# A change to a kernel

A Trainium2 kernel in raw Bass. Each change is traced through the code before it is run; then its result is given, and at the end why.

## The inputs

From the reference program:

~~~python
kernel_name = 'mk_flamingo_gated_d1_seqx_r4_f5d648'
~~~

The reference program's inputs, by name, type and shape:

~~~text
x: float32 [4, 512, 256]
ctx_2048: float32 [4, 512, 512]
g_xattn: float32 [1]
g_ffn: float32 [1]
L0_xattn_w_qkv: float32 [768, 256]
L0_xattn_w_proj: float32 [256, 256]
L0_xattn_b_proj: float32 [256]
L0_ffn_router_w: float32 [256, 8]
L0_ffn_w1: float32 [8, 256, 1024]
L0_ffn_w2: float32 [8, 1024, 256]
L0_ffn_bias: float32 [1, 1, 256]
~~~

## The kernel

This version passes the check below. Parts that the changes do not touch are left out, as marked.

~~~python
from contextlib import ExitStack
import concourse.bass as bass
from concourse import mybir
ALU = mybir.AluOpType
ACT = mybir.ActivationFunctionType
F32 = mybir.dt.float32
F32R = mybir.dt.float32r
BF16 = mybir.dt.bfloat16
U32 = mybir.dt.uint32
I32 = mybir.dt.int32
AX_X = mybir.AxisListType.X
P = 128
B, T, C = 4, 512, 256
H, D = 16, 16
TC = 512
NKEY = TC + T
KT = NKEY // P
QT = T // P
G, HG = 4, 4
NGROUP = B * G
E, F, TOPK = 8, 1024, 2
NTOK = B * T
CAP = NTOK // E
SLOTS = TOPK * CAP
NSLOT = E * SLOTS
ROW = C + TOPK + 1
NPART = 3
PAIRS = [(0, 0), (0, 1), (0, 2), (1, 0), (1, 1), (2, 0)]
KROWS = len(PAIRS) * D
AROWS = KROWS + NPART
EPS = 1e-5
ROOT_SEED = 1597463007.0
NEWTON = 3
NORM_LINKS = 6 + 3 * NEWTON
NOBODY = 1 << 20
DROPPED = 1 << 16
SLOTS_PER_GROUP = 16
STEPS = NGROUP * SLOTS_PER_GROUP
PERIOD = G * SLOTS_PER_GROUP
LEAD = 24
TURN = PERIOD - LEAD
NP = 4
def steps_at(c):
    s, p, g = c % SLOTS_PER_GROUP, c % PERIOD, c // SLOTS_PER_GROUP
    behind = 1 <= g <= NGROUP
    if behind and s == 1:
        yield "copy_out", g - 1
    if c < STEPS:
        yield "scores", c
    if 2 <= c <= STEPS and s % 2 == 0:
        yield "values", (s // 2 - 1) % KT
    if s % 2 and c + LEAD < STEPS:
        yield "max", c + LEAD - 1
        yield "max", c + LEAD
    if behind and s == 1 and g + 3 < NGROUP:
        yield "load", g + 3
    if s == 2 and g >= 3 and g + 1 < NGROUP:
        yield "set_v", g + 1
    if behind and s == 5:
        yield "turn_out", g - 1
    if s == 10 and g + 1 < NGROUP:
        yield "turn_max", g + 1
    for name in ROUTE_AT.get(p, []) if c >= PERIOD else []:
        yield name, c // PERIOD - 1
ROUTE_AT = {7: ["attn_t0"], 8: ["attn_t1"], 12: ["proj0"], 14: ["proj1"], 15: ["norm2"],
            23: ["x1_t0"], 24: ["x1_t1"], 29: ["router"], 31: ["top2"], 34: ["ranks"], 37: ["scatter"]}
SHARED = ("turn_out", "turn_max", "attn_t0", "attn_t1", "proj0", "proj1", "x1_t0", "x1_t1", "router",
          "ranks")
TURNS = 2 * G + 8
class Tally:
    def __init__(self):
        self.n, self.reg, self.per = 0, None, 0
    def step(self, m=1):
        self.n += m
    def at(self, d=0):
        return self.n + d if self.reg is None else self.reg * self.per + (self.n + d)
    def begin(self, reg, per):
        self.reg, self.per, self.n0 = reg, per, self.n
    def end(self, turns):
        assert self.n - self.n0 == self.per, (self.n - self.n0, self.per)
        self.n, self.reg = self.n0 + self.per * turns, None
def build(nc, x_in, ctx_kT, ctx_v, g_x, g_f, w_qkvT, w_projT, b_proj, router_w, w1, w2, bias, out):
    stack = ExitStack()
    phase1 = ExitStack()
    phase2 = ExitStack()
    def sb(name, shape, dt, where=stack):
        return where.enter_context(nc.sbuf_tensor(name, shape, dt))
    def sem(name):
        return stack.enter_context(nc.semaphore(name))
    with stack:
# ... lines 91 to 99 left out
        bias_row = sb("bias_row", [P, C], F32)
        x_sb = sb("x_sb", [P, B * QT, C], F32)
        w1_raw = [sb("w1_raw0", [P, 2, F], F32)]
        w2_raw = [sb("w2_raw0", [P, F // P, C], F32)]
        stats = sb("stats", [P, QT, 6], F32)
        meanvar = sb("meanvar", [P, QT, 2], F32)
        rstd = sb("rstd", [P, QT], F32)
        var = sb("var", [P, QT], F32)
        held_p = sb("held_p", [P, 10], F32)
        held = sb("held", [P, 2], F32)
        root_t = sb("root_t", [P, QT], F32)
        v_stash = sb("v_stash", [P, 2, B, QT, C], F32, phase1)
        v_ones = sb("v_ones", [P, KT, H, 2 * D], F32, phase1)
        q6 = sb("q6", [P, H, T], BF16, phase1)
        k6 = sb("k6", [P, H, NKEY], BF16, phase1)
        o_t = sb("o_t", [P, T], F32, phase1)
        o_nat = sb("o_nat", [P, QT, C], F32, phase1)
        o_natT = sb("o_natT", [P, 2, T], F32, phase1)
        w_p = sb("w_p", [P, 2, C], F32, phase1)
        w_r = sb("w_r", [P, 2, E], F32, phase1)
        xd = sb("xd", [P, QT, ROW], F32, phase1)
        x1T = sb("x1T", [P, 2, T], F32, phase1)
        rden = sb("rden", [P, QT, HG], F32, phase1)
# ... lines 123 to 142 left out
        empty = sb("empty", [P, ROW], F32, phase1)
        with ExitStack() as early:
            xn = sb("xn", [P, QT, C], F32, early)
            xnT = sb("xnT", [P, 2, T], F32, early)
            w_qkv = sb("w_qkv", [P, 2, 3 * C], F32, early)
            qk = sb("qk", [P, 4, T], F32, early)
            ctxk = sb("ctxk", [P, 2, T], F32, early)
        pexp = [sb(f"pexp{i}", [P, HG, T], F32, phase1) for i in range(NP)]
        phase1.close()
        w1_raw.append(sb("w1_raw1", [P, 2, F], F32, phase2))
        w2_raw.append(sb("w2_raw1", [P, F // P, C], F32, phase2))
        xe = [sb(f"xe{i}", [P, SLOTS // P, ROW], F32, phase2) for i in range(2)]
        tok_u = [sb(f"tok_u{i}", [P, SLOTS // P], U32, phase2) for i in range(2)]
        xeT = [sb(f"xeT_{h}", [P, 2, SLOTS], F32R, phase2) for h in ("hi", "lo")]
        w1_p = [[sb(f"w1_{h}{i}", [P, 2, F], F32R, phase2) for h in ("hi", "lo")] for i in range(2)]
        w2_p = [[sb(f"w2_{h}{i}", [P, F // P, C], F32R, phase2) for h in ("hi", "lo")] for i in range(2)]
        hid = sb("hid", [P, 4, SLOTS], F32, phase2)
        hid_p = [sb(f"hid_{h}", [P, F // P, SLOTS], F32R, phase2) for h in ("hi", "lo")]
        y_sb = [sb(f"y_sb{i}", [P, SLOTS // P, C], F32, phase2) for i in range(2)]
        phase2.close()
        ps = stack.enter_context(nc.psum_tensor("ps", [P, 8, 512], F32))
        q_dram = nc.dram_tensor("q_parts", (B, NPART, C, T), BF16, kind="Internal").ap()
        k_dram = nc.dram_tensor("k_parts", (B, NPART, C, NKEY), BF16, kind="Internal").ap()
        slot_dram = nc.dram_tensor("slot_rows", (NSLOT, ROW), F32, kind="Internal").ap()
# ... lines 167 to 180 left out
        st_ready, exp_done = sem("scores_ready"), sem("exp_done")
        pv_done, o_copied = sem("pv_done"), sem("o_copied")
        v_set = sem("v_set")
        misc_ready, misc_free = sem("misc_ready"), sem("misc_free")
        shift_done = sem("shift_parts_done")
        x1_done, xd_done = sem("x1_done"), sem("xd_done")
        lexp_done, hot_done, slot_done = sem("lexp_done"), sem("hot_done"), sem("slot_done")
        res_done, res_out, scattered = sem("residual_done"), sem("residual_stored"), sem("scattered")
        w_raw_in = [sem(f"w_raw_in{i}") for i in range(2)]
        xe_in = [sem(f"xe_in{i}") for i in range(2)]
        xeT_ready, xeT_done = sem("xeT_ready"), sem("xeT_done")
        w_cut = sem("w_cut")
        h_ready, h_out, hid_done = sem("h_ready"), sem("h_out"), sem("hid_done")
        hhi_done, y_ready, y_done = sem("hhi_done"), sem("y_ready"), sem("y_done")
        tok_done, added, rows_added = sem("tok_done"), sem("added"), sem("rows_added")
        xd_free = sem("xd_free")
        def bank(i, n=1):
            return ps[:, i, :] if n == 1 else ps[:, i:i + n, :]
        MISC = bank(7)
        SPE = SLOTS // P
        FT = F // P
        def run_steps(eng, steps, tallies, turn=TURN):
            steps(0, turn)
            with eng.Fori(0, B - 1) as i:
                for t, per in tallies:
                    t.begin(i, per)
                steps(turn, turn + PERIOD, i)
                for t, per in tallies:
                    t.end(B - 1)
            steps(turn + PERIOD * (B - 1), STEPS + PERIOD)
        block = stack.enter_context(nc.Block())
        @block.sync
        def _(sp):
            sp.sem_inc(parts_out, 6 * 16)
            sp.dma_start(gates[:, 0:1], g_x.broadcast_to([P, 1])).then_inc(gate_in, 16)
            sp.dma_start(gates[:, 1:2], g_f.broadcast_to([P, 1])).then_inc(gate_in, 16)
            sp.dma_start(x_sb[:, :, :], x_in.rearrange("(t p) c -> p t c", p=P)).then_inc(x_in_s, 16)
            sp.dma_start(w_qkv[:, :, :], w_qkvT.rearrange("(k p) n -> p k n", p=P)).then_inc(w_in, 16)
            sp.dma_start(b_row[:, :], b_proj.broadcast_to([P, C])).then_inc(consts_in, 16)
            sp.dma_start(bias_row[:, :], bias.broadcast_to([P, C])).then_inc(consts_in, 16)
            sp.dma_start(w_p[:, :, :], w_projT.rearrange("(k p) n -> p k n", p=P)).then_inc(consts_in, 16)
            sp.dma_start(w_r[:, :, :], router_w.rearrange("(k p) n -> p k n", p=P)).then_inc(consts_in, 16)
# ... lines 223 to 227 left out
            with sp.Fori(0, B) as b:
# ... lines 229 to 236 left out
                for i in range(NPART):
                    sp.dma_start(q_dram[bass.ds(b, 1), i].rearrange("a (m p) t -> p (a m) t", p=P),
                                 parts[:, i, 0:2, :]).then_inc(parts_out, 16)
                    sp.dma_start(k_dram[bass.ds(b, 1), i, :, TC:NKEY].rearrange("a (m p) t -> p (a m) t", p=P),
                                 parts[:, i, 2:4, :]).then_inc(parts_out, 16)
            def load_weights(e, k):
                sp.dma_start(w1_raw[k][:, :, :], w1[bass.ds(e, 1)].rearrange("a (k p) f -> p (a k) f", p=P)) \
                    .then_inc(w_raw_in[k], 16)
                sp.dma_start(w2_raw[k][:, :, :], w2[bass.ds(e, 1)].rearrange("a (k p) c -> p (a k) c", p=P)) \
                    .then_inc(w_raw_in[k], 16)
            def load_rows(e, k):
                sp.dma_start(xe[k][:, :, :], slot_dram[bass.ds(e * SLOTS, SLOTS), :]
                             .rearrange("(s p) c -> p s c", p=P)).then_inc(xe_in[k], 16)
            def load_group(b, g):
                for r, (pq, pk) in enumerate(PAIRS):
                    sp.dma_start(q6[r * D:(r + 1) * D, HG * g:HG * (g + 1), :],
                                 q_dram[bass.ds(b, 1), pq, HG * D * g:HG * D * (g + 1), :]
                                 .rearrange("a (h d) t -> d (a h) t", d=D)).then_inc(qk_in[g], 16)
                    sp.dma_start(k6[r * D:(r + 1) * D, HG * g:HG * (g + 1), :],
                                 k_dram[bass.ds(b, 1), pk, HG * D * g:HG * D * (g + 1), :]
                                 .rearrange("a (h d) t -> d (a h) t", d=D)).then_inc(qk_in[g], 16)
# ... lines 258 to 267 left out
            def shift_rows(g):
                shifts.step()
                sp.wait_ge(shift_done, shifts.at())
                for i in range(NPART):
                    sp.dma_start(q6[KROWS + i:KROWS + i + 1, HG * g:HG * (g + 1), :]
                                 .rearrange("o h (q t) -> o (h q) t", t=P),
                                 neg_parts[:, i, :]).then_inc(shift_in[g], 16)
            def steps(c0, c1, i=0):
                for c in range(c0, c1):
                    for what, n in steps_at(c):
                        if what == "scores":
                            st.step(2)
                        elif what == "load":
                            sp.wait_ge(st_ready, st.at(-4))
                            load_group(i + n // G, n % G)
                        elif what == "turn_max":
                            shift_rows(n % G)
            shift_rows(0)
            run_steps(sp, steps, [(st, 2 * PERIOD), (shifts, G)], turn=2)
            sp.wait_ge(pv_done, NGROUP * KT)
            sp.wait_ge(scattered, B * QT * TOPK * 16)
            sp.wait_ge(res_out, B * 16)
            load_rows(0, 0)
            load_weights(1, 1)
            load_rows(1, 1)
            def reload(n, k):
                sp.wait_ge(w_cut, n + 1)
                load_weights(n + 2, k)
                sp.wait_ge(y_done, (n + 1) * SPE + 2)
                load_rows(n + 2, k)
            with sp.Fori(0, (E - 2) // 2) as j:
                reload(j * 2, 0)
                reload(j * 2 + 1, 1)
            sp.wait_ge(added, E * SPE * 16)
        @block.gpsimd
        def _(pool):
            link_n = Tally()
            def link(ins):
                ins.then_inc(chain_p, 1)
                link_n.step()
                pool.wait_ge(chain_p, link_n.at())
            def touch(k):
                return pool.tensor_tensor(held_p[:, k:k + 1], held_p[:, 9:10], held_p[:, 9:10], ALU.mult)
            def hold(k):
                touch(k).then_inc(chain_p, 1)
                link_n.step()
            def copy(dst, src):
                names = {2: "p (a) -> p a", 3: "p (a b) -> p a b", 4: "p (a b c) -> p a b c"}[len(src.shape)]
                units = {k: 1 for k in "abc"[:len(src.shape) - 2]}
                one = held_p[0:src.shape[0], 9:10].rearrange(names, **units)
                return pool.tensor_tensor(dst, src, one.to_broadcast(list(src.shape)), ALU.mult)
            def spread(row, n):
                return row[:, :].rearrange("p (o c) -> p o c", o=1).to_broadcast([P, n, C])
            pool.sem_inc(cparts_done, 1)
# ... lines 322 to 338 left out
            link(pool.memset(empty[:, :], 0.0))
            pool.memset(empty[:, C + TOPK:ROW], float(NOBODY)).then_inc(empty_done, 1)
            def batch(b):
                pool.wait_ge(ctxk_in, (b + 1) * 16)
                pool.wait_ge(cparts_out, (b + 1) * (3 * 16))
                link(copy(c_parts[:, 0], ctxk[:, :, :]))
                link(pool.tensor_tensor(ctxk[:, :, :], ctxk[:, :, :], c_parts[:, 0], ALU.subtract))
                link(copy(c_parts[:, 1], ctxk[:, :, :]))
                pool.tensor_tensor(c_parts[:, 2], ctxk[:, :, :], c_parts[:, 1], ALU.subtract) \
                    .then_inc(cparts_done, 1)
# ... lines 349 to 357 left out
            def set_v(b, g):
                for half in range(2):
                    ins = copy(
                        v_ones[:, half * QT:(half + 1) * QT, HG * g:HG * (g + 1), 0:D],
                        v_stash[:, half, bass.ds(b, 1), :, HG * D * g:HG * D * (g + 1)]
                        .rearrange("p o t (h d) -> p (o t) h d", d=D))
                ins.then_inc(v_set, 1)
            for g in range(G):
                set_v(0, g)
            def cut_max():
                pool.wait_ge(misc_free, turn.at())
                link(copy(neg_parts[:, 0, :], neg_m[:, :]))
                link(pool.tensor_tensor(neg_m[:, :], neg_m[:, :], neg_parts[:, 0, :], ALU.subtract))
                link(copy(neg_parts[:, 1, :], neg_m[:, :]))
                pool.tensor_tensor(neg_parts[:, 2, :], neg_m[:, :], neg_parts[:, 1, :], ALU.subtract) \
                    .then_inc(shift_done, 1)
            turn.step()
            cut_max()
            pool.wait_ge(gates_done, 1)
            pool.wait_ge(consts_in, 4 * 16)
            pool.tensor_scalar(bias_row[:, :], bias_row[:, :], tanh_g[:, 1:2], None, ALU.mult)
            link(pool.tensor_scalar(b_row[:, :], b_row[:, :], tanh_g[:, 0:1], None, ALU.mult))
            pool.wait_ge(xn_done, B)
            pool.tensor_tensor(x_sb[:, :, :], x_sb[:, :, :], spread(b_row, B * QT), ALU.add).then_inc(xb_done, 1)
            def steps(c0, c1, i=0):
                for c in range(c0, c1):
                    for what, n in steps_at(c):
                        if what in SHARED:
                            turn.step()
                        if what == "values":
                            pv.step()
                        elif what == "set_v":
                            pool.wait_ge(pv_done, pv.at(-1 - 2 * KT))
                            set_v(i + n // G, n % G)
                        elif what == "turn_max":
                            pool.wait_ge(shift_in[(n - 1) % G], (i + ((n - 1) // G + 1)) * (16 * NPART))
                            cut_max()
                        elif what == "scatter":
                            rt.step()
                            pool.wait_ge(xd_done, rt.at())
                            rows = x_sb[:, bass.ds(i * QT + n * QT, QT), :]
                            pool.tensor_tensor(rows, rows, spread(bias_row, QT), ALU.add).then_inc(res_done, 1)
                            pool.wait_ge(empty_out, 16)
                            pool.wait_ge(slot_done, rt.at())
                            hold(0)
                            for t in range(QT):
                                for k in range(TOPK):
                                    pool.indirect_dma_start(
                                        out=slot_dram, out_offset=bass.IndirectOffsetOnAxis(
                                            ap=slot_u[:, t, k:k + 1], axis=0),
                                        in_=xd[:, t, :], in_offset=None,
                                        bounds_check=NSLOT - 1, oob_is_err=False).then_inc(scattered, 16)
                            pool.wait_ge(res_done, rt.at())
                            hold(1)
                            pool.dma_start(out[bass.ds(i * T + n * T, T), :].rearrange("(q p) c -> p q c", p=P),
                                           rows).then_inc(res_out, 16)
                            pool.wait_ge(scattered, rt.at() * (QT * TOPK * 16))
                            touch(2).then_inc(xd_free, 1)
            run_steps(pool, steps, [(pv, G * KT), (turn, TURNS), (rt, 1), (link_n, 3 * G + 2)])
            def add_rows(n, k):
                pool.wait_ge(tok_done, n + 1)
                link(touch(8))
                for s in range(SPE):
                    pool.wait_ge(y_done, n * SPE + (s + 3))
                    hold(3 + s)
                    pool.indirect_dma_start(
                        out=out, out_offset=bass.IndirectOffsetOnAxis(ap=tok_u[k][:, s:s + 1], axis=0),
                        in_=y_sb[k][:, s, :], in_offset=None, bounds_check=NTOK - 1, oob_is_err=False,
                        compute_op=ALU.add).then_inc(added, 16)
                pool.wait_ge(added, n * (SPE * 16) + SPE * 16)
                touch(7).then_inc(rows_added, 1)
            pool.wait_ge(res_out, B * 16)
            with pool.Fori(0, E // 2) as j:
                link_n.begin(j, 2 * (SPE + 1))
                add_rows(j * 2, 0)
                add_rows(j * 2 + 1, 1)
                link_n.end(E // 2)
        @block.scalar
        def _(act):
            act.sem_inc(qkv_out, 6)
            act.sem_inc(xnT_done, 2)
            act.sem_inc(h_out, 4)
            act.wait_ge(gate_in, 32)
            act.activation(tanh_g[:, :], gates[:, :], ACT.Tanh).then_inc(gates_done, 1)
            with act.Fori(0, B) as b:
                for k in range(2):
                    act.wait_ge(xnT_ready, b * 2 + (k + 1))
                    act.activation(xnT[:, k, :], bank(k), ACT.Copy).then_inc(xnT_done, 1)
                act.wait_ge(parts_done, b + 1)
                for m in range(4):
# ... lines 448 to 450 left out
                for j in range(2):
                    act.wait_ge(qkv_ready, b * 6 + (5 + j))
                    act.activation(v_stash[:, 1, bass.ds(b, 1), 2 * j:2 * j + 2, :].rearrange("p o t c -> p (o t c)"),
                                   bank(6 + j), ACT.Copy).then_inc(qkv_out, 1)
            st, kt_n, turn, oc, rt, tmax = (Tally() for _ in range(6))
            def evict(dst, scale=1.0, src=MISC):
                turn.step()
                act.wait_ge(misc_ready, turn.at())
                return act.activation(dst, src, ACT.Copy, scale=scale).then_inc(misc_free, 1)
            def turn_max():
                tmax.step()
                evict(neg_m[:, :], -1.0, MISC[0:SLOTS_PER_GROUP, 0:P])
            def steps(c0, c1, i=0):
                for c in range(c0, c1):
                    for what, n in steps_at(c):
                        if what == "scores":
                            kt, pair = c % SLOTS_PER_GROUP // 2, c % 2
                            buf = pexp[kt % NP]
                            if pair == 0:
                                kt_n.step()
                                if c >= 2 * NP:
                                    act.wait_ge(pv_done, kt_n.at(-NP))
                            for j in range(2):
                                st.step()
                                act.wait_ge(st_ready, st.at())
                                act.activation(buf[:, 2 * pair + j, :], bank(4 + j), ACT.Exp).then_inc(exp_done, 1)
                        elif what == "copy_out":
                            oc.step()
                            act.wait_ge(pv_done, oc.at() * KT)
                            act.wait_ge(misc_ready, turn.at())
                            act.activation(o_t[:, :], bank(6), ACT.Copy).then_inc(o_copied, 1)
                        elif what == "turn_max":
                            act.wait_ge(shift_done, tmax.at())
                            turn_max()
                        elif what in ("attn_t0", "attn_t1"):
                            evict(o_natT[:, int(what[-1]), :])
                        elif what in ("x1_t0", "x1_t1"):
                            evict(x1T[:, int(what[-1]), :])
                        elif what in SHARED:
                            turn.step()
                        elif what == "top2":
                            rt.step()
                            act.wait_ge(misc_free, turn.at())
                            act.activation(lexp[:, :, :], lshift[:, :, :], ACT.Exp).then_inc(lexp_done, 1)
            turn_max()
            act.wait_ge(parts_done, B + 1)
            act.wait_ge(cparts_done, B + 1)
            run_steps(act, steps, [(st, 2 * PERIOD), (kt_n, G * KT), (turn, TURNS), (oc, G), (rt, 1), (tmax, G)])
            with act.Fori(0, E) as e:
                for f in range(FT):
                    act.wait_ge(h_ready, e * FT + (f + 1))
                    act.wait_ge(hid_done, e * FT + (f + 1))
                    act.activation(hid[:, f % 4, :], bank(2 + f % 4), ACT.Gelu_apprx_tanh).then_inc(h_out, 1)
                    act.wait_ge(h_out, e * FT + (f + 5))
                    act.activation(hid_p[0][:, f, :], hid[:, f % 4, :], ACT.Copy).then_inc(hhi_done, 1)
        @block.vector
        def _(dve):
            link_n = Tally()
            def link(ins):
                ins.then_inc(chain_v, 1)
                link_n.step()
                dve.wait_ge(chain_v, link_n.at())
            def hold():
                dve.tensor_copy(held[:, 0:1], held[:, 1:2]).then_inc(chain_v, 1)
                link_n.step()
            def x_row(b, t):
                return x_sb[:, bass.ds(b * QT + t, 1), :].rearrange("p o c -> p (o c)")
            def layer_norm(dst, b, done):
# ... lines 519 to 535 left out
                for t in range(QT):
                    ins = dve.tensor_scalar(dst[:, t, 0:C], x_row(b, t), meanvar[:, t, 0:1],
                                            rstd[:, t:t + 1], ALU.subtract, ALU.mult)
                ins.then_inc(done, 1)
            def cut(b):
                dve.wait_ge(qkv_out, b * 6 + 10)
                dve.wait_ge(parts_out, (b + 1) * (6 * 16))
                link(dve.tensor_copy(parts[:, 0], qk[:, :, :]))
                link(dve.tensor_tensor(qk[:, :, :], qk[:, :, :], parts[:, 0], ALU.subtract))
                link(dve.tensor_copy(parts[:, 1], qk[:, :, :]))
                dve.tensor_tensor(parts[:, 2], qk[:, :, :], parts[:, 1], ALU.subtract).then_inc(parts_done, 1)
            dve.sem_inc(parts_done, 1)
            dve.sem_inc(hid_done, 4)
            dve.sem_inc(y_done, 2)
            dve.memset(k6[KROWS:P, 0:1, :], 1.0).then_inc(one_row, 1)
            link(dve.memset(held[:, :], 0.0))
            dve.wait_ge(x_in_s, 16)
# ... lines 553 to 561 left out
            def row_max(u):
                unit.step()
                dve.wait_ge(s_ready, unit.at())
                group, j = u // SLOTS_PER_GROUP, u % SLOTS_PER_GROUP
                dve.reduce_max(mx[:, group % 2, j:j + 1], bank(2 * (u % 2), 2).rearrange("p a t -> p (a t)"),
                               AX_X).then_inc(max_done, 1)
            def wait_turn():
                turn.step()
                dve.wait_ge(misc_ready, turn.at())
            def per_row(x, n, shape):
                return x.rearrange("p (q o) -> p q o", o=1).to_broadcast(shape)
            def steps(c0, c1, i=0):
                for c in range(c0, c1):
                    for what, n in steps_at(c):
# ... lines 576 to 587 left out
                        elif what in ("proj0", "proj1"):
# ... lines 589 to 592 left out
                            dve.scalar_tensor_tensor(out=rows, in0=MISC, scalar=tanh_g[:, 0:1], in1=rows,
                                                     op0=ALU.mult, op1=ALU.add).then_inc(misc_free, 1)
                        elif what == "norm2":
                            dve.wait_ge(misc_free, turn.at())
                            rt.step()
                            dve.wait_ge(xd_free, rt.at())
                            layer_norm(xd, i + n, x1_done)
                        elif what == "router":
# ... lines 601 to 603 left out
                            dve.tensor_tensor(lshift[:, :, :], lg, per_row(lmax[:, :], E, [P, QT, E]),
                                              ALU.subtract).then_inc(misc_free, 1)
                        elif what == "top2":
                            dve.wait_ge(lexp_done, rt.at())
                            link(dve.tensor_reduce(lsum[:, :], lexp[:, :, :], AX_X, ALU.add))
                            link(dve.reciprocal(lsum[:, :], lsum[:, :]))
# ... lines 610 to 620 left out
                            for k in range(TOPK):
                                ins = dve.tensor_tensor(
                                    hot[:, :, k * E:(k + 1) * E],
                                    iota_e[:, :].rearrange("p (o e) -> p o e", o=1).to_broadcast([P, QT, E]),
                                    per_row(top_ef[:, :, k], E, [P, QT, E]), ALU.is_equal)
                            ins.then_inc(hot_done, 1)
                            dve.tensor_scalar(xd[:, :, C:C + TOPK], top[:, :, 0:TOPK], tanh_g[:, 1:2], None, ALU.mult)
                            dve.tensor_copy(xd[:, :, C + TOPK:ROW].rearrange("p q o -> p (q o)"),
                                            token_no[:, bass.ds((i + n) * QT, QT)]).then_inc(xd_done, 1)
                        elif what == "ranks":
                            wait_turn()
# ... lines 632 to 640 left out
                            dve.tensor_tensor(carry[:, :], carry[:, :], hot_sum[:, :], ALU.add)
                            link(dve.tensor_tensor(pos[:, :, :], pos[:, :, :], over[:, :, :], ALU.add))
                            link(dve.tensor_tensor(pos[:, :, :], pos[:, :, :], hot[:, :, :], ALU.mult))
                            link(dve.tensor_reduce(slot_f[:, :, :], pos[:, :, :].rearrange("p q (k e) -> p q k e", e=E),
                                                   AX_X, ALU.add))
                            dve.tensor_copy(slot_u[:, :, :], slot_f[:, :, :]).then_inc(slot_done, 1)
                        elif what in SHARED:
                            turn.step()
            for u in range(LEAD):
                row_max(u)
            turn.step()
            run_steps(dve, steps, [(unit, PERIOD), (turn, TURNS), (rt, 1),
                                   (link_n, G + NORM_LINKS + 1 + 8 + 4)])
            def cut_weights(k, step):
                if step in (0, 3):
                    raw, hi = (w1_raw, w1_p) if step == 0 else (w2_raw, w2_p)
                    return dve.tensor_copy(hi[k][0][:, :, :], raw[k][:, :, :])
                raw, part = (w1_raw, w1_p) if step < 3 else (w2_raw, w2_p)
                flat = [x[:, :, :].rearrange("p a b -> p (a b)") for x in (part[k][1], raw[k], part[k][0])]
                half = slice((step % 3 - 1) * F, (step % 3) * F)
                return dve.tensor_tensor(flat[0][:, half], flat[1][:, half], flat[2][:, half], ALU.subtract)
            def cut_rows(n, k):
                dve.wait_ge(rows_added, n + 1)
                dve.tensor_copy(tok_u[k][:, :], xe[k][:, :, ROW - 1]).then_inc(tok_done, 1)
                for c in range(2):
                    dve.wait_ge(xeT_ready, n * 2 + (c + 1))
                    link(dve.tensor_copy(xeT[0][:, c, :], bank(c)))
                    dve.tensor_tensor(xeT[1][:, c, :], bank(c), xeT[0][:, c, :], ALU.subtract).then_inc(xeT_done, 1)
            def results(n, k):
                for s in range(SPE):
                    dve.wait_ge(y_ready, n * SPE + (s + 1))
                    w = C + s * P // CAP
                    dve.tensor_scalar(y_sb[k][:, s, :], bank(6 + s % 2)[:, 0:C], xe[k][:, s, w:w + 1], None,
                                      ALU.mult).then_inc(y_done, 1)
            def hidden(n, k, more):
                if more:
                    cut_in(n + 1, 1 - k)
                for f in range(FT):
                    dve.wait_ge(hhi_done, n * FT + (f + 1))
                    dve.tensor_tensor(hid_p[1][:, f, :], hid[:, f % 4, :], hid_p[0][:, f, :], ALU.subtract) \
                        .then_inc(hid_done, 1)
                    if more and f < 6:
                        ins = cut_weights(1 - k, f)
                        if f == 5:
                            ins.then_inc(w_cut, 1)
                        else:
                            link(ins)
            def cut_in(n, k):
                dve.wait_ge(w_raw_in[k], raw_n(n, k))
            def raw_n(n, k):
                return (n - k) * 16 + 32
            dve.wait_ge(xe_in[0], 16)
            cut_in(0, 0)
            for step in range(5):
                link(cut_weights(0, step))
            cut_weights(0, 5).then_inc(w_cut, 1)
            cut_rows(0, 0)
            hidden(0, 0, True)
            def expert(n, k, more=True):
                dve.wait_ge(xe_in[k], (n - k) * 8 + 16)
                cut_rows(n, k)
                results(n - 1, 1 - k)
                hidden(n, k, more)
            with dve.Fori(0, (E - 2) // 2) as j:
                link_n.begin(j, 2 * (2 + 5))
                expert(j * 2 + 1, 1)
                expert(j * 2 + 2, 0)
                link_n.end((E - 2) // 2)
            expert(E - 1, 1, more=False)
            results(E - 1, 1)
        @block.tensor
        def _(pe):
            pe.wait_ge(w_in, 16)
            pe.wait_ge(consts_done, 1)
            with pe.Fori(0, B) as b:
                pe.wait_ge(xn_done, b + 1)
                for k in range(2):
# ... lines 718 to 738 left out
            def max_scores(u, i=0):
                g, j = u // SLOTS_PER_GROUP, u % SLOTS_PER_GROUP
                head, qt = g % G * HG + j // QT, j % QT
                if j == 0:
                    pe.wait_ge(qk_in[g % G], (i + (g // G + 1)) * (2 * 16 * len(PAIRS)))
                if u >= 2:
                    pe.wait_ge(max_done, unit.at(-1))
                for half in range(2):
                    mm = pe.matmul(bank(2 * (u % 2) + half), q6[0:KROWS, head, qt * P:(qt + 1) * P],
                                   k6[0:KROWS, head, half * 512:(half + 1) * 512], start=True, stop=True)
                mm.then_inc(s_ready, 1)
                unit.step()
            def take_turn(u=None):
                if u is None:
                    pe.wait_ge(misc_free, turn.at())
                turn.step()
            def turn_max(g, first=False):
                pe.wait_ge(max_done, group_units(g))
                take_turn(0 if first else None)
                pe.transpose(MISC[0:SLOTS_PER_GROUP, 0:P], mx[:, g % 2, :], ident[:, :]).then_inc(misc_ready, 1)
            tm = Tally()
            def group_units(g):
                tm.step()
                return tm.at() * SLOTS_PER_GROUP
            def steps(c0, c1, i=0):
                for c in range(c0, c1):
                    s = c % SLOTS_PER_GROUP
                    for what, n in steps_at(c):
                        if what == "max":
                            max_scores(n, i)
                        elif what == "scores":
# ... lines 770 to 772 left out
                            for j in range(2):
# ... lines 774 to 776 left out
                                pe.matmul(bank(4 + j), k6[0:AROWS, head, kt * P:(kt + 1) * P], q6[0:AROWS, head, :],
                                          start=True, stop=True).then_inc(st_ready, 1)
                                st.step()
                        elif what == "values":
# ... lines 781 to 801 left out
                        elif what in ("attn_t0", "attn_t1", "x1_t0", "x1_t1"):
# ... lines 803 to 806 left out
                            if what == "x1_t0":
                                pe.wait_ge(x1_done, rt.at())
                            src = o_nat if what[0] == "a" else xd
                            for q in range(QT):
# ... lines 811 to 829 left out
                        elif what == "ranks":
                            take_turn()
                            pe.wait_ge(hot_done, rt.at())
                            n16 = TOPK * E
                            for t in range(QT):
# ... lines 835 to 840 left out
            def to_out(c):
                return -1 if c < STEPS else 0
# ... lines 843 to 847 left out
            run_steps(pe, steps, [(unit, PERIOD), (st, 2 * PERIOD), (pv, G * KT), (turn, TURNS), (group, G),
                                  (rt, 1), (tm, G)])
            def rows(n, k):
                pe.wait_ge(xe_in[k], (n - k) * 8 + 16)
                for c in range(2):
                    for s in range(SPE):
                        mm = pe.transpose(bank(c)[:, s * P:(s + 1) * P], xe[k][:, s, c * P:(c + 1) * P], ident[:, :])
                    mm.then_inc(xeT_ready, 1)
            PASSES = [(0, 0), (0, 1), (1, 0)]
            def hidden(n, k):
                pe.wait_ge(w_cut, n + 1)
                pe.wait_ge(xeT_done, (n + 1) * 2)
                for f in range(FT):
                    pe.wait_ge(h_out, n * FT + (f + 1))
                    terms = [(c, a, b) for c in range(2) for a, b in PASSES]
                    for c, a, b in terms:
                        mm = pe.matmul(bank(2 + f % 4), w1_p[k][a][:, c, f * P:(f + 1) * P], xeT[b][:, c, :],
                                       start=(c, a, b) == terms[0], stop=(c, a, b) == terms[-1])
                    mm.then_inc(h_ready, 1)
            def results(n, k):
                pe.wait_ge(hid_done, (n + 1) * FT + 4)
                for s in range(SPE):
                    pe.wait_ge(y_done, n * SPE + (s + 1))
                    terms = [(f, a, b) for f in range(FT) for a, b in PASSES]
                    for f, a, b in terms:
                        mm = pe.matmul(bank(6 + s % 2)[:, 0:C], hid_p[a][:, f, s * P:(s + 1) * P], w2_p[k][b][:, f, :],
                                       start=(f, a, b) == terms[0], stop=(f, a, b) == terms[-1])
                    mm.then_inc(y_ready, 1)
            rows(0, 0)
            hidden(0, 0)
            with pe.Fori(0, (E - 2) // 2) as j:
                rows(j * 2 + 1, 1)
                results(j * 2, 0)
                hidden(j * 2 + 1, 1)
# ... lines 882 to 888 left out
_OUT = ((B, T, C), "float32")
def kernel(**inputs):
# ... lines 891 to 911 left out
    args = [nc.dram_tensor(k, v.shape, mybir.dt.from_np(v.dtype), kind="ExternalInput").ap()
            for k, v in arrays.items()]
    args.append(nc.dram_tensor("out", (NTOK, C), F32, kind="ExternalOutput").ap())
# ... lines 915 to 918 left out
~~~

## The check

Each version is built for the chip and then run in the instruction-level simulator with its race detector on. The run must end, and the outputs must be finite and agree with the reference within bounds. A version can fail by a data race, a semaphore race, a deadlock, NaN or inf, wrong values, a read of memory that it has not written, or a refusal by the build. The simulator fills memory that was never written with NaN and refuses most reads of bytes that still belong to an earlier tile.

## Change 1, to the kernel above

~~~diff
--- before.py
+++ after.py
@@ -108,10 +108,10 @@
         held_p = sb("held_p", [P, 10], F32)
         held = sb("held", [P, 2], F32)
         root_t = sb("root_t", [P, QT], F32)
+        k6 = sb("k6", [P, H, NKEY], BF16, phase1)
+        q6 = sb("q6", [P, H, T], BF16, phase1)
         v_stash = sb("v_stash", [P, 2, B, QT, C], F32, phase1)
         v_ones = sb("v_ones", [P, KT, H, 2 * D], F32, phase1)
-        q6 = sb("q6", [P, H, T], BF16, phase1)
-        k6 = sb("k6", [P, H, NKEY], BF16, phase1)
         o_t = sb("o_t", [P, T], F32, phase1)
         o_nat = sb("o_nat", [P, QT, C], F32, phase1)
         o_natT = sb("o_natT", [P, 2, T], F32, phase1)
@@ -149,13 +149,15 @@
             ctxk = sb("ctxk", [P, 2, T], F32, early)
         pexp = [sb(f"pexp{i}", [P, HG, T], F32, phase1) for i in range(NP)]
         phase1.close()
+        w1_p = [[sb(f"w1_{h}0", [P, 2, F], F32R, phase2) for h in ("hi", "lo")]]
+        w2_p = [[sb(f"w2_{h}0", [P, F // P, C], F32R, phase2) for h in ("hi", "lo")]]
         w1_raw.append(sb("w1_raw1", [P, 2, F], F32, phase2))
         w2_raw.append(sb("w2_raw1", [P, F // P, C], F32, phase2))
         xe = [sb(f"xe{i}", [P, SLOTS // P, ROW], F32, phase2) for i in range(2)]
         tok_u = [sb(f"tok_u{i}", [P, SLOTS // P], U32, phase2) for i in range(2)]
         xeT = [sb(f"xeT_{h}", [P, 2, SLOTS], F32R, phase2) for h in ("hi", "lo")]
-        w1_p = [[sb(f"w1_{h}{i}", [P, 2, F], F32R, phase2) for h in ("hi", "lo")] for i in range(2)]
-        w2_p = [[sb(f"w2_{h}{i}", [P, F // P, C], F32R, phase2) for h in ("hi", "lo")] for i in range(2)]
+        w1_p.append([sb(f"w1_{h}1", [P, 2, F], F32R, phase2) for h in ("hi", "lo")])
+        w2_p.append([sb(f"w2_{h}1", [P, F // P, C], F32R, phase2) for h in ("hi", "lo")])
         hid = sb("hid", [P, 4, SLOTS], F32, phase2)
         hid_p = [sb(f"hid_{h}", [P, F // P, SLOTS], F32R, phase2) for h in ("hi", "lo")]
         y_sb = [sb(f"y_sb{i}", [P, SLOTS // P, C], F32, phase2) for i in range(2)]
@@ -189,13 +191,16 @@
         w_raw_in = [sem(f"w_raw_in{i}") for i in range(2)]
         xe_in = [sem(f"xe_in{i}") for i in range(2)]
         xeT_ready, xeT_done = sem("xeT_ready"), sem("xeT_done")
-        w_cut = sem("w_cut")
+        w_hi, w1_lo, w2_lo = sem("w_hi"), sem("w1_lo"), sem("w2_lo")
         h_ready, h_out, hid_done = sem("h_ready"), sem("h_out"), sem("hid_done")
         hhi_done, y_ready, y_done = sem("hhi_done"), sem("y_ready"), sem("y_done")
         tok_done, added, rows_added = sem("tok_done"), sem("added"), sem("rows_added")
         xd_free = sem("xd_free")
         def bank(i, n=1):
             return ps[:, i, :] if n == 1 else ps[:, i:i + n, :]
+        def pieces(x):
+            flat = x[:, :, :].rearrange("p a b -> p (a b)")
+            return [flat[:, 0:F], flat[:, F:2 * F]]
         MISC = bank(7)
         SPE = SLOTS // P
         FT = F // P
@@ -284,14 +289,15 @@
                             shift_rows(n % G)
             shift_rows(0)
             run_steps(sp, steps, [(st, 2 * PERIOD), (shifts, G)], turn=2)
+            sp.wait_ge(st_ready, 2 * STEPS)
+            load_weights(1, 1)
             sp.wait_ge(pv_done, NGROUP * KT)
             sp.wait_ge(scattered, B * QT * TOPK * 16)
-            sp.wait_ge(res_out, B * 16)
             load_rows(0, 0)
-            load_weights(1, 1)
             load_rows(1, 1)
             def reload(n, k):
-                sp.wait_ge(w_cut, n + 1)
+                sp.wait_ge(w1_lo, n * 2 + 2)
+                sp.wait_ge(w2_lo, n * 2 + 2)
                 load_weights(n + 2, k)
                 sp.wait_ge(y_done, (n + 1) * SPE + 2)
                 load_rows(n + 2, k)
@@ -379,11 +385,17 @@
             link(pool.tensor_scalar(b_row[:, :], b_row[:, :], tanh_g[:, 0:1], None, ALU.mult))
             pool.wait_ge(xn_done, B)
             pool.tensor_tensor(x_sb[:, :, :], x_sb[:, :, :], spread(b_row, B * QT), ALU.add).then_inc(xb_done, 1)
+            def cut_w1(n, k):
+                for j, (lo, raw, hi) in enumerate(zip(pieces(w1_p[k][1]), pieces(w1_raw[k]), pieces(w1_p[k][0]))):
+                    pool.wait_ge(w_hi, n * 4 + (j + 1))
+                    pool.tensor_tensor(lo, raw, hi, ALU.subtract).then_inc(w1_lo, 1)
             def steps(c0, c1, i=0):
                 for c in range(c0, c1):
                     for what, n in steps_at(c):
                         if what in SHARED:
                             turn.step()
+                        if what == "norm2" and c >= STEPS:
+                            cut_w1(0, 0)
                         if what == "values":
                             pv.step()
                         elif what == "set_v":
@@ -394,9 +406,6 @@
                             cut_max()
                         elif what == "scatter":
                             rt.step()
-                            pool.wait_ge(xd_done, rt.at())
-                            rows = x_sb[:, bass.ds(i * QT + n * QT, QT), :]
-                            pool.tensor_tensor(rows, rows, spread(bias_row, QT), ALU.add).then_inc(res_done, 1)
                             pool.wait_ge(empty_out, 16)
                             pool.wait_ge(slot_done, rt.at())
                             hold(0)
@@ -407,6 +416,9 @@
                                             ap=slot_u[:, t, k:k + 1], axis=0),
                                         in_=xd[:, t, :], in_offset=None,
                                         bounds_check=NSLOT - 1, oob_is_err=False).then_inc(scattered, 16)
+                            pool.wait_ge(xd_done, rt.at())
+                            rows = x_sb[:, bass.ds(i * QT + n * QT, QT), :]
+                            pool.tensor_tensor(rows, rows, spread(bias_row, QT), ALU.add).then_inc(res_done, 1)
                             pool.wait_ge(res_done, rt.at())
                             hold(1)
                             pool.dma_start(out[bass.ds(i * T + n * T, T), :].rearrange("(q p) c -> p q c", p=P),
@@ -427,11 +439,16 @@
                 pool.wait_ge(added, n * (SPE * 16) + SPE * 16)
                 touch(7).then_inc(rows_added, 1)
             pool.wait_ge(res_out, B * 16)
-            with pool.Fori(0, E // 2) as j:
+            with pool.Fori(0, (E - 2) // 2) as j:
                 link_n.begin(j, 2 * (SPE + 1))
+                cut_w1(j * 2 + 1, 1)
                 add_rows(j * 2, 0)
+                cut_w1(j * 2 + 2, 0)
                 add_rows(j * 2 + 1, 1)
-                link_n.end(E // 2)
+                link_n.end((E - 2) // 2)
+            cut_w1(E - 1, 1)
+            add_rows(E - 2, 0)
+            add_rows(E - 1, 1)
         @block.scalar
         def _(act):
             act.sem_inc(qkv_out, 6)
@@ -457,6 +474,11 @@
                 turn.step()
                 act.wait_ge(misc_ready, turn.at())
                 return act.activation(dst, src, ACT.Copy, scale=scale).then_inc(misc_free, 1)
+            def cut_high(n, k):
+                act.wait_ge(w_raw_in[k], (n - k) * 16 + 32)
+                for raw, part in ((w1_raw, w1_p), (w2_raw, w2_p)):
+                    for hi, src in zip(pieces(part[k][0]), pieces(raw[k])):
+                        act.activation(hi, src, ACT.Copy).then_inc(w_hi, 1)
             def turn_max():
                 tmax.step()
                 evict(neg_m[:, :], -1.0, MISC[0:SLOTS_PER_GROUP, 0:P])
@@ -492,17 +514,27 @@
                             rt.step()
                             act.wait_ge(misc_free, turn.at())
                             act.activation(lexp[:, :, :], lshift[:, :, :], ACT.Exp).then_inc(lexp_done, 1)
+                        if what == "proj0" and c >= STEPS:
+                            cut_high(0, 0)
             turn_max()
             act.wait_ge(parts_done, B + 1)
             act.wait_ge(cparts_done, B + 1)
             run_steps(act, steps, [(st, 2 * PERIOD), (kt_n, G * KT), (turn, TURNS), (oc, G), (rt, 1), (tmax, G)])
-            with act.Fori(0, E) as e:
+            def hidden(n):
                 for f in range(FT):
-                    act.wait_ge(h_ready, e * FT + (f + 1))
-                    act.wait_ge(hid_done, e * FT + (f + 1))
+                    act.wait_ge(h_ready, n * FT + (f + 1))
+                    act.wait_ge(hid_done, n * FT + (f + 1))
                     act.activation(hid[:, f % 4, :], bank(2 + f % 4), ACT.Gelu_apprx_tanh).then_inc(h_out, 1)
-                    act.wait_ge(h_out, e * FT + (f + 5))
+                    act.wait_ge(h_out, n * FT + (f + 5))
                     act.activation(hid_p[0][:, f, :], hid[:, f % 4, :], ACT.Copy).then_inc(hhi_done, 1)
+            hidden(0)
+            with act.Fori(0, (E - 2) // 2) as j:
+                cut_high(j * 2 + 1, 1)
+                hidden(j * 2 + 1)
+                cut_high(j * 2 + 2, 0)
+                hidden(j * 2 + 2)
+            cut_high(E - 1, 1)
+            hidden(E - 1)
         @block.vector
         def _(dve):
             link_n = Tally()
@@ -646,19 +678,18 @@
                             dve.tensor_copy(slot_u[:, :, :], slot_f[:, :, :]).then_inc(slot_done, 1)
                         elif what in SHARED:
                             turn.step()
+                        if what == "x1_t1" and c >= STEPS:
+                            cut_w2(0, 0, 0)
+                            cut_w2(0, 0, 1)
+            def cut_w2(n, k, j):
+                dve.wait_ge(w_hi, n * 4 + (j + 3))
+                dve.tensor_tensor(pieces(w2_p[k][1])[j], pieces(w2_raw[k])[j], pieces(w2_p[k][0])[j],
+                                  ALU.subtract).then_inc(w2_lo, 1)
             for u in range(LEAD):
                 row_max(u)
             turn.step()
             run_steps(dve, steps, [(unit, PERIOD), (turn, TURNS), (rt, 1),
                                    (link_n, G + NORM_LINKS + 1 + 8 + 4)])
-            def cut_weights(k, step):
-                if step in (0, 3):
-                    raw, hi = (w1_raw, w1_p) if step == 0 else (w2_raw, w2_p)
-                    return dve.tensor_copy(hi[k][0][:, :, :], raw[k][:, :, :])
-                raw, part = (w1_raw, w1_p) if step < 3 else (w2_raw, w2_p)
-                flat = [x[:, :, :].rearrange("p a b -> p (a b)") for x in (part[k][1], raw[k], part[k][0])]
-                half = slice((step % 3 - 1) * F, (step % 3) * F)
-                return dve.tensor_tensor(flat[0][:, half], flat[1][:, half], flat[2][:, half], ALU.subtract)
             def cut_rows(n, k):
                 dve.wait_ge(rows_added, n + 1)
                 dve.tensor_copy(tok_u[k][:, :], xe[k][:, :, ROW - 1]).then_inc(tok_done, 1)
@@ -672,41 +703,25 @@
                     w = C + s * P // CAP
                     dve.tensor_scalar(y_sb[k][:, s, :], bank(6 + s % 2)[:, 0:C], xe[k][:, s, w:w + 1], None,
                                       ALU.mult).then_inc(y_done, 1)
-            def hidden(n, k, more):
-                if more:
-                    cut_in(n + 1, 1 - k)
+            def hidden(n, k, first=False):
                 for f in range(FT):
                     dve.wait_ge(hhi_done, n * FT + (f + 1))
                     dve.tensor_tensor(hid_p[1][:, f, :], hid[:, f % 4, :], hid_p[0][:, f, :], ALU.subtract) \
                         .then_inc(hid_done, 1)
-                    if more and f < 6:
-                        ins = cut_weights(1 - k, f)
-                        if f == 5:
-                            ins.then_inc(w_cut, 1)
-                        else:
-                            link(ins)
-            def cut_in(n, k):
-                dve.wait_ge(w_raw_in[k], raw_n(n, k))
-            def raw_n(n, k):
-                return (n - k) * 16 + 32
-            dve.wait_ge(xe_in[0], 16)
-            cut_in(0, 0)
-            for step in range(5):
-                link(cut_weights(0, step))
-            cut_weights(0, 5).then_inc(w_cut, 1)
+                    if f in (1, 3) and not first:
+                        cut_w2(n, k, f // 2)
             cut_rows(0, 0)
-            hidden(0, 0, True)
-            def expert(n, k, more=True):
-                dve.wait_ge(xe_in[k], (n - k) * 8 + 16)
+            hidden(0, 0, first=True)
+            def expert(n, k):
                 cut_rows(n, k)
                 results(n - 1, 1 - k)
-                hidden(n, k, more)
+                hidden(n, k)
             with dve.Fori(0, (E - 2) // 2) as j:
-                link_n.begin(j, 2 * (2 + 5))
+                link_n.begin(j, 4)
                 expert(j * 2 + 1, 1)
                 expert(j * 2 + 2, 0)
                 link_n.end((E - 2) // 2)
-            expert(E - 1, 1, more=False)
+            expert(E - 1, 1)
             results(E - 1, 1)
         @block.tensor
         def _(pe):
@@ -855,7 +870,7 @@
                     mm.then_inc(xeT_ready, 1)
             PASSES = [(0, 0), (0, 1), (1, 0)]
             def hidden(n, k):
-                pe.wait_ge(w_cut, n + 1)
+                pe.wait_ge(w1_lo, n * 2 + 2)
                 pe.wait_ge(xeT_done, (n + 1) * 2)
                 for f in range(FT):
                     pe.wait_ge(h_out, n * FT + (f + 1))
@@ -865,11 +880,13 @@
                                        start=(c, a, b) == terms[0], stop=(c, a, b) == terms[-1])
                     mm.then_inc(h_ready, 1)
             def results(n, k):
-                pe.wait_ge(hid_done, (n + 1) * FT + 4)
+                pe.wait_ge(w2_lo, n * 2 + 2)
                 for s in range(SPE):
                     pe.wait_ge(y_done, n * SPE + (s + 1))
                     terms = [(f, a, b) for f in range(FT) for a, b in PASSES]
                     for f, a, b in terms:
+                        if s == 0 and (a, b) == PASSES[0]:
+                            pe.wait_ge(hid_done, n * FT + (f + 5))
                         mm = pe.matmul(bank(6 + s % 2)[:, 0:C], hid_p[a][:, f, s * P:(s + 1) * P], w2_p[k][b][:, f, :],
                                        start=(f, a, b) == terms[0], stop=(f, a, b) == terms[-1])
                     mm.then_inc(y_ready, 1)
~~~

### Trace

1. The diff, in order.
 - `k6`, `q6` go to the head of phase1. Expert-0 `w1_p`, `w2_p` go to the head of phase2.
 - `w_cut` becomes `w_hi` (ACT), `w1_lo` (Pool), `w2_lo` (DVE). `pieces` gives two halves of 2048 columns.
 - SP: `load_weights(1, 1)` follows `st_ready >= 2*STEPS`. The `res_out` wait goes. `reload` waits on both lo semaphores.
 - Pool: `cut_w1` is added, at "norm2" of the tail and in the expert loop. The bias add moves behind the scatters. The loop is peeled.
 - ACT: `cut_high` is added, at "proj0" of the tail and between experts. The loop is unrolled by two.
 - DVE: `cut_w2` replaces `cut_weights`. `cut_in` and the `xe_in` waits are removed. The link period becomes 4.
 - PE: `hidden` waits on `w1_lo`. `results` waits on `w2_lo`, and on `hid_done` per f.

2. Which old bytes lie under the early tiles? `k6` is 16*1024*2 = 32 KiB and `q6` is 16 KiB. The four expert-0 cut tiles are 4*8 = 32 KiB, so they cover `k6` exactly. `w1_raw1` and `w2_raw1` are 16 KiB, so they cover `q6` exactly. `xe0` then begins at the start of `v_stash`, and the later tiles run over `v_stash`, `v_ones`, `o_t` and onward. Total growth is none in phase1 or phase2, so space is unaffected.

3. Is `k6` finished when ACT writes `w1_p[0][0]`? `STEPS` is 256 and the tail runs c = 232..319. "proj0" with c >= 256 is c = 268 only. Before it ACT has passed `act.wait_ge(st_ready, st.at())` for all 512 score matmuls. The Trainium skill's TensorE page says matmuls start and complete in program order, so the earlier max matmuls are finished too. Pool and DVE write the lo tiles after `w_hi`, so they inherit that order. SP's `wait_ge(st_ready, 2 * STEPS)` covers `q6` the same way. These accesses are ordered.

4. Do the `w_hi` counts fit? `cut_high` makes four increments per expert: w1, w1, w2, w2. Expert 0 gives 1..4. Pool waits 1, 2 and DVE waits 3, 4. For n = 3, Pool waits 13, 14 and DVE waits 15, 16. For n = 7, the values are 29, 30 and 31, 32. One in-order engine makes all the increments, so no other increment can meet a wait. `w1_lo` and `w2_lo` advance by 2 per expert, matching `n * 2 + 2`.

5. Is an old cut overwritten too early? `cut_high(2, 0)` follows ACT's `hidden(1)`, hence `h_ready` 16. PE issues `results(0, 0)` before `hidden(1, 1)`, so its reads of `w2_p[0]` are finished. Reload of the raw tiles waits for both lo semaphores, and these imply `w_hi` 4n+2 and 4n+4, so ACT's raw reads are also done. `w_raw_in[k] >= (n - k) * 16 + 32` is 32, 32, 64, 64 for n = 0..3, the full count of two DMAs per load. This closes.

6. Does the tail wait in a circle? ACT's `cut_high(0, 0)` waits only for the raw weights; the line issuing `load_weights(0, 0)` is left out. Pool at c = 271 and DVE at c = 280 wait on ACT alone. In the expert part, ACT `cut_high(1)` follows `hidden(0)`, Pool's `cut_w1(1, 1)` waits on that, and DVE `cut_w2(1, 1)` sits in `hidden(1)` at f = 1, 3, after ACT's cuts. No cycle appears in the printed lines.

7. Does the moved Pool bias add still come after the reads of `x_sb`? It keeps `pool.wait_ge(xd_done, rt.at())`. The scatter now relies on `slot_done` for `xd`. DVE issues the `xd` writes in "top2" before several `link` waits and the "ranks" instructions, and VectorE is strict FIFO per the skill, so `slot_done` covers them. `hold(0)` and `hold(1)` remain, so 3*G + 2 links hold. The store keeps `res_done`. The `res_out` wait that SP loses guarded no phase2 byte, since `x_sb` and `out` lie outside; Pool keeps its own `res_out` wait before the row adds.

8. Are new operands legal? ACT Copy from F32 to F32R is already the form of `hid_p[0]`. Pool's `tensor_tensor` takes F32 and F32R from SBUF only, with no PSUM operand. The Trainium skill does not say anything against F32R on Pool.

9. PE `results`: `n * FT + (f + 5)` with the initial 4 means f + 1 tiles of this expert; f = 7 gives (n+1)*8+4, the old value. DVE links: `cut_rows` has two, two experts give 4. Pool: one `link(touch(8))` plus four holds, 5 per expert, 10 per loop trip. These counts agree.

10. The removed waits: `dve.wait_ge(xe_in[0], 16)` and, in `expert`, `dve.wait_ge(xe_in[k], (n - k) * 8 + 16)`. What did they guard? `cut_rows` begins with `dve.wait_ge(rows_added, n + 1)` and then `dve.tensor_copy(tok_u[k][:, :], xe[k][:, :, ROW - 1])`. That copy reads `xe[k]` directly on DVE. The line that would order it indirectly, `dve.wait_ge(xeT_ready, ...)`, comes after it.

11. Could `rows_added` order it? `add_rows(n)` increments it after `tok_done`, which the copy itself raises. So the first experts' waits must be met by increments from start-up (those lines are left out), not by the load. `cut_w2(0, 0, *)` waits only on `w_hi`, which carries weights. Neither knows of `xe_in`.

12. Run expert 0. DVE's last phase1 work is "ranks" at c = 290, whose last instruction raises `slot_done`. Pool scatters only after that, SP waits `scattered` = 4*4*2*16 = 512, and only then issues `load_rows(0, 0)`. DVE meanwhile goes on to `cut_rows(0, 0)` and reads `xe[0]`. The read comes before the DMA write, and no edge joins them. The bytes read are old `v_stash` values.

13. Expert 1 repeats it: `xe[1]` is loaded on SP and DVE has only passed events tied to `xe_in[0]`. For n = 2, SP reloads `xe[0]` after `y_done` 6, and DVE's `cut_rows(2, 0)` reads it with no wait on that reload. The later reads in `results` are covered, since `y_ready` follows PE's `xe_in` wait in `rows`.

14. Ranking. The unordered DVE read of `xe[k]` against the row-load DMA holds on every schedule. For expert 0 it also takes stale `v_stash` data, which could be named a stale read. The SBUF reuse here is by address in raw allocation, those bytes were written, and the plain defect is two accesses that nothing orders. Wrong token numbers in `tok_u` would follow if it were let through. The forecast is a data race on `xe`, with a stale-data report as the next likeliest.

Verdict before the run: it fails with a data race (chance of passing: 4 in 100).

### Result

The version read memory that it had not written, or went out of bounds.

~~~text
RuntimeError: Attempt to read data for sbuf tensor xe0 (id: 74) accessed memory that's potentially conflicting with
  - v_stash (line 87, 
~~~

## Trying a fix

Step 12 found it: the message's `xe0` (id 74) is the tile `cut_rows(0, 0)` copies, and `v_stash` (line 87, then cut off) owns the old bytes. DVE needs `xe_in[k]` before that copy; a wait inside `cut_rows` also mends step 13's later experts.

~~~diff
--- before.py
+++ after.py
@@ -693,4 +693,5 @@
             def cut_rows(n, k):
                 dve.wait_ge(rows_added, n + 1)
+                dve.wait_ge(xe_in[k], (n - k) * 8 + 16)
                 dve.tensor_copy(tok_u[k][:, :], xe[k][:, :, ROW - 1]).then_inc(tok_done, 1)
                 for c in range(2):
~~~

The wait counts 16, 16, 32, 32 for experts 0 to 3, one load each, so every copy into `tok_u` follows its rows. A circle is unlikely: the reload for expert n + 2 needs `y_done` from `results(n, k)`, which DVE issues before `cut_rows(n + 2, k)`. No link or space changes. The remaining risk is a second fault among the new cuts or the moved bias add, hidden because the run stopped at expert 0. Chance of passing: 88 in 100.

The patched version passed the check.

The pass confirms that the `xe_in` wait is enough for this check, on every expert; the patched version was not run on a chip. The patch cures the fault. It takes back only the removal of the waits and keeps the new cuts. It closes no circle either: the next wait, on `xeT_ready`, needs the same load through PE's `rows`. Waits before the calls of `cut_rows` would serve as well.

## Why change 1 failed

The deciding rule is the check's own: it refuses a read of bytes that still belong to an earlier tile. Before the change `dve.wait_ge(xe_in[0], 16)` and, in `expert`, `dve.wait_ge(xe_in[k], (n - k) * 8 + 16)` protected the copy.

A chip would be harmed (not run): the Trainium skill's DMA page says that data has landed only at the full semaphore count, so `tok_u` could hold converted `v_stash` values and send result rows to wrong tokens.

The trace in hindsight. Steps 10 to 12 reached the real lines, the missing edge and the order of events. Step 14 chose the wrong report. It set the stale read aside because "those bytes were written", but they had been written as `v_stash`, and `xe0` had not been written at all. Step 12 had already placed the read before the DMA write, so the refusal is met first. A race report needs no such order and would fit expert 2, whose `xe[0]` was loaded once before (not run).

Step 12 also states the early read as certain. No line forces it; it follows from how much work separates `slot_done` from the load.

Step 7 uses strict FIFO to say that `slot_done` covers the `xd` writes. The Trainium skill's VectorE page warns that its DRAIN is not a data-visibility fence, so FIFO alone, with no semaphore, does not prove completion; here Pool waits for `slot_done`, which a later VectorE instruction raises. The patched version keeps that order, and its pass settles nothing about the chip.

To carry over. When a change removes a wait on a load, find every direct read of the loaded tile that stands ahead of the next indirect wait. If the tile reuses the bytes of an earlier one and its first read runs before its first write in the simulated run, expect this checker's earlier-tile refusal before a race report.
